# A separate, compressed attention tail for the last group, with retimed neighbouring steps and reused tile tags

A Trainium2 kernel in Tile, reviewed for correctness before it was run.

## The reference

~~~python
import numpy as np
import jax
import jax.numpy as jnp
def _softmax(x, axis=-1):
    return jax.nn.softmax(x, axis=axis)
def _gelu(x):
    return jax.nn.gelu(x, approximate=True)
def _silu(x):
    return jax.nn.silu(x)
def _sigmoid(x):
    return jax.nn.sigmoid(x)
def _layernorm(x, axis=-1, eps=1e-5):
    m = jnp.mean(x, axis=axis, keepdims=True)
    v = jnp.var(x, axis=axis, keepdims=True)
    return (x - m) / jnp.sqrt(v + eps)
def _scatter_add(tgt, idx, src, axis=0):
    return tgt.at[idx].add(src)
def _segment_sum(src, seg, n):
    return jax.ops.segment_sum(src, seg, n)
kernel_name = 'mk_adj_resnorm_d2_adj_512_7682bf'
def setup_inputs(seed: int = 0):
    np.random.seed(seed)
    _w = jnp.asarray
    def _rec_inputs():
        import jax
        import jax.numpy as jnp
        _gk = jax.random.key(seed)
        x = 7.22e-05 + 1 * jax.random.normal(jax.random.fold_in(_gk, 1), (128, 128, 512), jnp.float32)
        _a = jax.random.bernoulli(jax.random.fold_in(_gk, 2), 0.125, (128, 128))
        _a = jnp.logical_or(_a, jnp.swapaxes(_a, -1, -2))
        _a = jnp.logical_or(_a, jnp.eye(128, dtype=bool))
        _af = _a.astype(jnp.float32)
        adj = _af
        return x, adj
    x, adj = _rec_inputs()
    def _L0_gnn_setup():
        import jax, jax.numpy as jnp
        import numpy as np
        B, N, D = (8, 2048, 512)
        key = jax.random.key(seed)
        k1, k2, k3, k4, k5 = jax.random.split(key, 5)
        neuron_states = jax.random.normal(k1, (B, N, D), dtype=jnp.float32)
        adjacency = jax.random.randint(k2, (N, N), 0, 2).astype(jnp.float32)
        scale = 1.0 / np.sqrt(D)
        Wq = jax.random.normal(k3, (D, D), dtype=jnp.float32) * scale
        Wk = jax.random.normal(k4, (D, D), dtype=jnp.float32) * scale
        Wv = jax.random.normal(k5, (D, D), dtype=jnp.float32) * scale
        return {'neuron_states': neuron_states, 'adjacency': adjacency, 'Wq': Wq, 'Wk': Wk, 'Wv': Wv}
    _L0_gnn_all = _L0_gnn_setup()
    _L0_gnn_in = {k: v for k, v in _L0_gnn_all.items() if k in ('Wq', 'Wk', 'Wv', )}
    del _L0_gnn_all
    def _L1_gnn_setup():
        import jax, jax.numpy as jnp
        import numpy as np
        B, N, D = (4, 2048, 512)
        H, HD = (8, 64)
        key = jax.random.key(seed)
        ks = jax.random.split(key, 6)
        x = jax.random.normal(ks[0], (B, N, D), dtype=jnp.float32)
        adj = (jax.random.uniform(ks[1], (N, N)) < 0.1).astype(jnp.float32)
        adj = jnp.maximum(adj, jnp.eye(N, dtype=jnp.float32))
        s = 0.02
        Wq = jax.random.normal(ks[2], (D, H * HD), dtype=jnp.float32) * s
        Wk = jax.random.normal(ks[3], (D, H * HD), dtype=jnp.float32) * s
        Wv = jax.random.normal(ks[4], (D, H * HD), dtype=jnp.float32) * s
        bq = jnp.zeros((H * HD,), dtype=jnp.float32)
        bk = jnp.zeros((H * HD,), dtype=jnp.float32)
        bv = jnp.zeros((H * HD,), dtype=jnp.float32)
        return {'x': x, 'adj': adj, 'Wq': Wq, 'bq': bq, 'Wk': Wk, 'bk': bk, 'Wv': Wv, 'bv': bv}
    _L1_gnn_all = _L1_gnn_setup()
    _L1_gnn_in = {k: v for k, v in _L1_gnn_all.items() if k in ('Wq', 'bq', 'Wk', 'bk', 'Wv', 'bv', )}
    del _L1_gnn_all
    return {
        "x": x,
        "adj": adj,
        "L0_gnn_Wq": _L0_gnn_in["Wq"],
        "L0_gnn_Wk": _L0_gnn_in["Wk"],
        "L0_gnn_Wv": _L0_gnn_in["Wv"],
        "L1_gnn_Wq": _L1_gnn_in["Wq"],
        "L1_gnn_bq": _L1_gnn_in["bq"],
        "L1_gnn_Wk": _L1_gnn_in["Wk"],
        "L1_gnn_bk": _L1_gnn_in["bk"],
        "L1_gnn_Wv": _L1_gnn_in["Wv"],
        "L1_gnn_bv": _L1_gnn_in["bv"],
    }
def reference(x, adj, L0_gnn_Wq, L0_gnn_Wk, L0_gnn_Wv, L1_gnn_Wq, L1_gnn_bq, L1_gnn_Wk, L1_gnn_bk, L1_gnn_Wv, L1_gnn_bv):
    import jax
    import jax.numpy as jnp
    def _L0_gnn_ref(neuron_states, adjacency, Wq, Wk, Wv):
        import jax, jax.numpy as jnp
        import numpy as np
        B, N, D = (8, 2048, 512)
        q = jnp.einsum('bnd,ed->bne', neuron_states, Wq)
        k = jnp.einsum('bnd,ed->bne', neuron_states, Wk)
        v = jnp.einsum('bnd,ed->bne', neuron_states, Wv)
        rel = jnp.einsum('bnd,bmd->bnm', q, k)
        rel = adjacency.T[None, :, :] * rel
        rel = rel / jnp.linalg.norm(rel, axis=2, keepdims=True)
        return jnp.einsum('bnm,bmd->bnd', rel, v)
    def _L1_gnn_ref(x, adj, Wq, bq, Wk, bk, Wv, bv):
        import jax, jax.numpy as jnp
        import numpy as np
        B, N, D = (4, 2048, 512)
        H, HD = (8, 64)
        b, n, _ = x.shape
        q = (x @ Wq + bq).reshape(b, n, H, HD)
        k = (x @ Wk + bk).reshape(b, n, H, HD)
        v = (x @ Wv + bv).reshape(b, n, H, HD)
        scores = jnp.einsum('bihd,bjhd->bhij', q, k) / jnp.sqrt(jnp.float32(HD))
        mask = jnp.where(adj == 0, jnp.float32(-1000000000.0), jnp.float32(0.0))
        scores = scores + mask[None, None, :, :]
        weights = jax.nn.softmax(scores, axis=-1)
        out = jnp.einsum('bhij,bjhd->bihd', weights, v)
        return out.reshape(b, n, H * HD)
    x = _layernorm(x + _L0_gnn_ref(x, adj, L0_gnn_Wq, L0_gnn_Wk, L0_gnn_Wv), axis=-1)
    x = _layernorm(x + _L1_gnn_ref(x, adj, L1_gnn_Wq, L1_gnn_bq, L1_gnn_Wk, L1_gnn_bk, L1_gnn_Wv, L1_gnn_bv), axis=-1)
    return x
~~~

## The kernel before

This version passed the check below.

~~~python
from contextlib import ExitStack
import concourse.bass as bass
import concourse.tile as tile
from concourse import mybir
from concourse._compat import with_exitstack
F32 = mybir.dt.float32
AF = mybir.ActivationFunctionType
ALU = mybir.AluOpType
AX = mybir.AxisListType
EPS = 1e-5
NEG = -1e9
@with_exitstack
def kernel_body(
    ctx: ExitStack,
    tc: tile.TileContext,
    x: bass.AP,
    adj: bass.AP,
    wq0: bass.AP,
    wk0: bass.AP,
    wv0: bass.AP,
    wq1: bass.AP,
    bq1: bass.AP,
    wk1: bass.AP,
    bk1: bass.AP,
    wv1: bass.AP,
    bv1: bass.AP,
    out: bass.AP,
):
    nc = tc.nc
    B, N, D = x.shape
    P = 128
    H, HD = 8, 64
    G = 4
    NG = B // G
    C = D // P
    HF = D // 2
    assert N == P and D == H * HD and B % G == 0 and G * N == D
    const = ctx.enter_context(tc.tile_pool(name="const", bufs=1))
    one = ctx.enter_context(tc.tile_pool(name="one", bufs=1))
    two = ctx.enter_context(tc.tile_pool(name="two", bufs=2))
    xpool = ctx.enter_context(tc.tile_pool(name="xpool", bufs=2))
    small = ctx.enter_context(tc.tile_pool(name="small", bufs=4))
    dram = ctx.enter_context(tc.tile_pool(name="dram", bufs=2, space=bass.MemoryType.DRAM))
    ps_a = ctx.enter_context(tc.tile_pool(name="ps_a", bufs=2, space=bass.MemoryType.PSUM))
    ps_b = ctx.enter_context(tc.tile_pool(name="ps_b", bufs=1, space=bass.MemoryType.PSUM))
    ps_s = ctx.enter_context(tc.tile_pool(name="ps_s", bufs=1, space=bass.MemoryType.PSUM))
    ps_m = ctx.enter_context(tc.tile_pool(name="ps_m", bufs=2, space=bass.MemoryType.PSUM))
    Q = 32
    A = P // Q
    def chunked(w):
        return w.rearrange("(c p) e -> p c e", p=P)
    def big(tag, name):
        return one.tile([P, C, D], F32, tag=tag, name=name)
    wq_s = big("yT", "wq0_s")
    nc.sync.dma_start(wq_s, chunked(wq0))
    wk_s = big("v0", "wk0_s")
    nc.sync.dma_start(wk_s, chunked(wk0))
    X, XL = {}, {}
    def load(g, h):
        X[g, h] = xpool.tile([P, 2, D], F32, tag="x", name=f"x_{g}_{h}")
        b0 = g * G + 2 * h
        nc.sync.dma_start(X[g, h], x[b0:b0 + 2].rearrange("b n d -> n b d"))
    def load_staged(g, h, src=None):
        b0 = g * G + 2 * h
        src, tag = (x[b0:b0 + 2], "x") if src is None else (src, "h")
        XL[g, h] = two.tile([P, 2, A, C, Q], F32, tag="xl", name=f"xl_{tag}{g}_{h}")
        t = XL[g, h].rearrange("p b a c r -> p (b a) (c r)")
        rows = src.rearrange("b (a s) d -> s (b a) d", s=Q)
        for q in range(A):
            nc.sync.dma_start(t[q * Q:(q + 1) * Q], rows[:, :, q * P:(q + 1) * P])
    for h in range(2):
        load_staged(0, h)
    wv_s = one.tile([P, 2, 2, A, C, Q], F32, tag="tx1", name="wv0_s")
    for q in range(A):
        nc.sync.dma_start(wv_s[q * Q:(q + 1) * Q].rearrange("p h b a c r -> p (h b a) (c r)"),
                          wv0[:, q * P:(q + 1) * P].rearrange("(a s) d -> s a d", s=Q))
    adj_sb = const.tile([P, N], F32, name="adj_sb")
    nc.sync.dma_start(adj_sb, adj)
    for h in range(2):
        load(0, h)
    raw = {}
    for name, w, tag in (("q", wq1, "qT"), ("k", wk1, "kT"), ("v", wv1, "x1T")):
        raw[name] = big(tag, f"w{name}1_s")
        for q in range(A):
            nc.sync.dma_start(raw[name][q * Q:(q + 1) * Q],
                              w[q * P:(q + 1) * P].rearrange("(c r) e -> r c e", r=Q))
    b1 = {}
    for name, b in (("q", bq1), ("k", bk1)):
        b1[name] = const.tile([P, C], F32, name=f"b{name}1_sb")
        nc.sync.dma_start(b1[name], b.rearrange("(c p) -> p c", p=P))
    bv_b = const.tile([P, D], F32, name="bv_b")
    nc.sync.dma_start(bv_b, bass.AP(tensor=bv1.tensor, offset=bv1.offset, ap=[[0, P], [1, D]]))
    ones = const.tile([P, 1], F32, name="ones")
    nc.vector.memset(ones, 1.0)
    mhalf = const.tile([P, G], F32, name="mhalf")
    nc.vector.memset(mhalf, -0.5)
    mask = const.tile([P, D], F32, name="mask")
    for a in range(H // 2):
        nc.vector.tensor_scalar(mask.rearrange("p (q a r) -> p q a r", q=A, a=H // 2)[:, :, a, :],
                                adj_sb.rearrange("p (q r) -> p q r", q=A), 0.0, NEG, op0=ALU.is_equal, op1=ALU.mult)
    wc = {n: const.tile([P, 7, 2, HF], F32, name=f"wc_{n}") for n in ("m", "v0", "q", "k", "v1")}
    def weight_sums(t, a21, eng):
        eng.tensor_tensor(t[:, 4], a21, t[:, 3], op=ALU.add)
        eng.tensor_tensor(t[:, 5], t[:, 4], t[:, 0], op=ALU.subtract)
        eng.tensor_tensor(t[:, 6], t[:, 0], a21, op=ALU.subtract)
        eng.tensor_tensor(t[:, 2], t[:, 1], t[:, 5], op=ALU.subtract)
    def place(t, a21, dc, e, src, copy):
        if dc >= 2:
            dst = t[:, 3 if e else 1, dc - 2]
        else:
            dst = a21[:, dc] if e else t[:, 0, dc]
        copy(dst, src)
    def quadrants(t):
        return t.rearrange("p (q c r) -> p c q r", q=A, c=C)
    m21 = two.tile([P, 2, HF], F32, tag="w", name="m21")
    wq_p = one.tile([P, C, C, A, Q], F32, tag="v1", name="wq0_p")
    for ec in range(C):
        copy = nc.scalar.copy if ec % 2 else nc.vector.tensor_copy
        copy(wq_p[:, ec], quadrants(wq_s[:, ec]))
    for dc in range(C):
        p = ps_a.tile([P, D], F32, tag="a", name=f"pM_{dc}")
        for ec in range(C):
            nc.tensor.matmul(p, wq_p[:, ec, dc].rearrange("p q r -> p (q r)"), quadrants(wk_s[:, ec]),
                             start=(ec == 0), stop=(ec == C - 1))
        for e in range(2):
            place(wc["m"], m21, dc, e, p[:, e * HF:(e + 1) * HF], nc.scalar.copy if e else nc.vector.tensor_copy)
    v21 = two.tile([P, 2, HF], F32, tag="w", name="v21")
    for h in range(2):
        for dh in range(2):
            dst = wc["v0"][:, 3 if h else 1] if dh else v21 if h else wc["v0"][:, 0]
            nc.vector.transpose(dst.rearrange("p c (t s) -> p c t s", s=Q),
                                wv_s[:, h, :, :, 2 * dh:2 * dh + 2, :].rearrange("p b a c r -> p c (b a) r"))
    def layer1_weights(name, key):
        w, t = raw[name], wc[key]
        nc.gpsimd.tensor_copy(t[:, 0], w[:, 0:2, 0:HF])
        nc.gpsimd.tensor_copy(t[:, 1], w[:, 2:4, 0:HF])
        nc.gpsimd.tensor_copy(t[:, 3], w[:, 2:4, HF:D])
        weight_sums(t, w[:, 0:2, HF:D], nc.gpsimd)
    XT, TX, YT, V0, REL, X1T, TX1, QT, KT, V1 = ({} for _ in range(10))
    SOFT = {}
    def transpose_quarter(dst, g, h, dh):
        nc.vector.transpose(quarter(dst, dh, h).rearrange("p c (t s) -> p c t s", s=Q),
                            XL[g, h][:, :, :, 2 * dh:2 * dh + 2, :].rearrange("p b a c r -> p c (b a) r"))
    def quarter(t, dh, th):
        return t[:, 2 * dh:2 * dh + 2, 2 * th:2 * th + 2, :].rearrange("p c b n -> p c (b n)")
    def token_sums(t, xT, dh):
        if dh == 0:
            nc.vector.tensor_tensor(t[:, 0], quarter(xT, 0, 1), quarter(xT, 0, 0), op=ALU.subtract)
        else:
            nc.vector.tensor_tensor(t[:, 1], quarter(xT, 1, 1), t[:, 0], op=ALU.subtract)
            nc.gpsimd.tensor_tensor(t[:, 2], quarter(xT, 1, 1), quarter(xT, 0, 1), op=ALU.subtract)
            nc.gpsimd.tensor_tensor(t[:, 3], quarter(xT, 1, 0), t[:, 1], op=ALU.subtract)
    def x_transpose(g, dh, h):
        if dh == 0 and h == 0:
            XT[g] = one.tile([P, C, G, P], F32, tag="xT", name=f"xT_{g}")
            TX[g] = one.tile([P, 4, 2, HF], F32, tag="tx", name=f"tx_{g}")
        transpose_quarter(XT[g], g, h, dh)
        if h:
            token_sums(TX[g], XT[g], dh)
    X1D, WD = {}, {}
    def x1_spill(g, h):
        X1D[g, h] = dram.tile([2, P, D], F32, tag="x1d", name=f"x1d_{g}_{h}", bufs=6)
        nc.sync.dma_start(X1D[g, h].rearrange("b n d -> n b d"), X[g, h])
    def x1_stage(g, h):
        load_staged(g, h, X1D[g, h])
    def x1_transpose(g, dh, h):
        if dh == 0 and h == 0:
            X1T[g] = one.tile([P, C, G, P], F32, tag="x1T", name=f"x1T_{g}")
            TX1[g] = one.tile([P, 4, 2, HF], F32, tag="tx1", name=f"tx1_{g}")
        transpose_quarter(X1T[g], g, h, dh)
        if h:
            token_sums(TX1[g], X1T[g], dh)
    def graph(g, b):
        return X[g, b // 2][:, b % 2, :]
    class Projection:
        def __init__(self, kind, g):
            self.kind, self.g = kind, g
            self.name = f"{kind}_{g}"
            self.w = wc[kind]
            self.wide = kind in ("v0", "v1")
        def begin(self):
            k, g = self.kind, self.g
            if k in ("m", "v0"):
                self.xT, self.t = XT[g], TX[g]
            else:
                self.xT, self.t = X1T[g], TX1[g]
            if k == "m":
                YT[g] = self.y = one.tile([P, C, G, P], F32, tag="yT", name=f"yT_{g}")
            elif k == "q":
                QT[g] = self.y = one.tile([P, C, G, P], F32, tag="qT", name=f"qT_{g}")
            elif k == "k":
                KT[g] = self.y = one.tile([P, C, G, P], F32, tag="kT", name=f"kT_{g}")
            elif k == "v0":
                V0[g] = self.y = one.tile([P, G, D], F32, tag="v0", name=f"v0_{g}")
            else:
                V1[g] = self.y = one.tile([P, G, D], F32, tag="v1", name=f"v1_{g}")
            self.s = one.tile([P, 3, 2, HF], F32, tag="s", name=f"s_{self.name}")
        def out(self, eh, th):
            if self.wide:
                return self.y[:, 2 * th:2 * th + 2, eh * HF:(eh + 1) * HF]
            return quarter(self.y, eh, th)
        def product(self, i, bank, start):
            b = {1: (0, 0), 2: (1, 0), 3: (1, 1)}.get(i)
            x_ = quarter(self.xT, *b) if b else self.t[:, {5: 0, 6: 1, 7: 2, 4: 3}[i]]
            w_ = self.w[:, i - 1]
            for m in range(2):
                for k in range(2):
                    l, r = (x_, w_) if self.wide else (w_, x_)
                    nc.tensor.matmul(bank[:, m, :], l[:, k, m * P:(m + 1) * P], r[:, k, :],
                                     start=start and m == 0 and k == 0, stop=(m == 1 and k == 1),
                                     skip_group_check=True)
        def empty(self, dst, bank, eh):
            k = self.kind
            if k in ("m", "v0", "v1"):
                nc.scalar.copy(dst, bank)
            else:
                for m in range(2):
                    nc.scalar.activation(dst[:, m], bank[:, m], AF.Identity,
                                         bias=b1[k][:, 2 * eh + m:2 * eh + m + 1])
        def add(self, eh, th, bank, s):
            nc.vector.tensor_tensor(self.out(eh, th), bank, self.s[:, s], op=ALU.add)
        def step(self, i):
            if i == 1:
                self.begin()
                self.a = ps_a.tile([P, 2, HF], F32, tag="a", name=f"pa_{self.name}")
                self.product(1, self.a, True)
                self.empty(self.s[:, 0], self.a, 0)
            elif i == 5:
                self.b = ps_b.tile([P, 2, HF], F32, tag="b", name=f"pb_{self.name}")
                self.product(5, self.b, True)
                self.empty(self.s[:, 1], self.b, 1)
            elif i == 2:
                d = ps_b.tile([P, 2, HF], F32, tag="d", name=f"pd_{self.name}")
                self.product(2, d, True)
                self.add(0, 0, d, 0)
            elif i == 6:
                self.product(6, self.a, False)
                self.empty(self.s[:, 2], self.a, 0)
            elif i == 3:
                self.product(3, self.b, False)
                self.add(0, 1, self.b, 2)
            elif i == 7:
                self.product(7, self.a, False)
                self.add(1, 1, self.a, 1)
            elif i == 4:
                self.product(4, self.a, False)
                self.empty(self.out(1, 0), self.a, 1)
    def l0_score(g, b):
        if b == 0:
            REL[g] = (one.tile([P, G, P], F32, tag="rel", name=f"rel_{g}"),
                      one.tile([P, G, P], F32, tag="sq", name=f"sq_{g}"))
        rel, sq = REL[g]
        p = ps_m.tile([P, P], F32, tag="m", name=f"pst_{g}_{b}")
        for dc in range(C):
            nc.tensor.matmul(p, XT[g][:, dc, b, :], YT[g][:, dc, b, :], start=(dc == 0), stop=(dc == C - 1))
        nc.vector.tensor_tensor(rel[:, b], p, adj_sb, op=ALU.mult)
        nc.gpsimd.tensor_tensor(sq[:, b], rel[:, b], rel[:, b], op=ALU.mult)
    RN, ST = {}, {}
    def l0_norm(g):
        _, sq = REL[g]
        pn = ps_m.tile([P, G], F32, tag="m", name=f"pn_{g}")
        for b in range(G):
            nc.tensor.matmul(pn[:, b:b + 1], sq[:, b, :], ones, start=True, stop=True)
        ss = small.tile([P, G], F32, tag="ss", name=f"ss_{g}")
        nc.vector.tensor_copy(ss, pn)
        RN[g] = small.tile([P, G], F32, tag="rn", name=f"rn_{g}")
        nc.gpsimd.tensor_tensor(RN[g], ss, mhalf, op=ALU.pow)
        ST[g] = small.tile([P, G, 2], F32, tag="stats", name=f"st0_{g}")
    def statistics(h, stats, b, tag):
        bs = small.tile([P, 6], F32, tag="bs", name=f"bs_{tag}")
        nc.vector.bn_stats(bs, h)
        nc.vector.bn_aggr(stats[:, b, :], bs)
    def inverse_std(stats, n, tag):
        ve = small.tile([P, G], F32, tag="ve", name=f"ve_{tag}")
        nc.gpsimd.tensor_scalar(ve[:, :n], stats[:, :n, 1], EPS, None, op0=ALU.add)
        rstd = small.tile([P, G], F32, tag="rstd", name=f"rstd_{tag}")
        nc.gpsimd.tensor_tensor(rstd[:, :n], ve[:, :n], mhalf[:, :n], op=ALU.pow)
        return rstd
    def shift(stats, rstd, n, tag):
        nm = small.tile([P, G], F32, tag="nm", name=f"nm_{tag}")
        nc.gpsimd.tensor_scalar(nm[:, :n], stats[:, :n, 0], -1.0, None, op0=ALU.mult)
        sh = small.tile([P, G], F32, tag="sh", name=f"sh_{tag}")
        nc.gpsimd.tensor_tensor(sh[:, :n], nm[:, :n], rstd[:, :n], op=ALU.mult)
        return sh
    def normalized(h, b, rstd, sh):
        nc.scalar.activation(h, h, AF.Identity, bias=sh[:, b:b + 1], scale=rstd[:, b:b + 1])
    def l0_out(g, b):
        p = ps_m.tile([P, D], F32, tag="m", name=f"po0_{g}_{b}")
        nc.tensor.matmul(p, REL[g][0][:, b, :], V0[g][:, b, :], start=True, stop=True)
        h = graph(g, b)
        nc.vector.scalar_tensor_tensor(h, p, RN[g][:, b:b + 1], h, op0=ALU.mult, op1=ALU.add)
        statistics(h, ST[g], b, f"0_{g}_{b}")
    def l0_rstd(g):
        rstd = inverse_std(ST[g], G, f"0_{g}")
        RN[g] = rstd, shift(ST[g], rstd, G, f"0_{g}")
    def l0_layernorm(g, b):
        normalized(graph(g, b), b, *RN[g])
    def attn_scores(g, b):
        p = ps_s.tile([P, 2, A, H // 2, Q], F32, tag="s", name=f"ps_{g}_{b}")
        for a in range(H // 2):
            for s in range(2):
                r = slice(s * HD, (s + 1) * HD)
                nc.tensor.matmul(p[:, s, :, a, :], QT[g][r, a, b, :], KT[g][r, a, b, :], start=True, stop=True)
        w = two.tile([P, 2, A, H // 2, Q], F32, tag="w", name=f"w_{g}_{b}")
        nc.vector.scalar_tensor_tensor(w.rearrange("p s q a r -> p s (q a r)"),
                                       p.rearrange("p s q a r -> p s (q a r)"), HD ** -0.5,
                                       mask[:, None, :].to_broadcast([P, 2, D]), op0=ALU.mult, op1=ALU.add)
        nmax = small.tile([P, H], F32, tag="nmax", name=f"nmax_{g}_{b}")
        sums = small.tile([P, H], F32, tag="sums", name=f"sums_{g}_{b}")
        SOFT[g, b] = [w, nmax, sums]
    def attn_max(g, b):
        w, nmax, _ = SOFT[g, b]
        for s in range(2):
            nc.vector.tensor_reduce(nmax[:, s * (H // 2):(s + 1) * (H // 2)], w[:, s].rearrange("p q a r -> p a q r"),
                                    axis=AX.XY, op=ALU.max, negate=True)
    def attn_exp(g, b, i0):
        w, nmax, sums = SOFT[g, b]
        for i in (i0, i0 + 1):
            s, a = divmod(i, H // 2)
            nc.scalar.activation(w[:, s, :, a, :], w[:, s, :, a, :], AF.Exp, bias=nmax[:, i:i + 1],
                                 accum_out=sums[:, i:i + 1])
    def attn_spill(g, b, s):
        if s == 0:
            WD[g, b] = dram.tile([P, A, 2, H // 2 * Q], F32, tag="wd", name=f"wd_{g}_{b}")
        nc.sync.dma_start(WD[g, b][:, :, s], SOFT[g, b][0][:, s].rearrange("p q a r -> p q (a r)"))
    def attn_stage(g, b):
        wl = one.tile([P, A, H, Q], F32, tag="wl", name=f"wl_{g}_{b}")
        SOFT[g, b][0] = wl
        rows = WD.pop((g, b)).rearrange("(a s) q t f -> s a q (t f)", s=Q)
        for q in range(A):
            nc.sync.dma_start(wl[q * Q:(q + 1) * Q].rearrange("p a i r -> p a (i r)"), rows[:, :, q, :])
    def attn_transpose(g, b):
        wT = one.tile([P, H, A, Q], F32, tag="wT", name=f"wT_{g}_{b}")
        nc.vector.transpose(wT, SOFT[g, b][0].rearrange("p a i r -> p i a r"))
        SOFT[g, b][0] = wT
    OD = {}
    def attn_out(g, b):
        wT, _, sums = SOFT.pop((g, b))
        p = ps_m.tile([P, H // 2, P], F32, tag="m", name=f"po1_{g}_{b}")
        for a in range(H // 2):
            for s in range(2):
                h = 2 * a + s
                nc.tensor.matmul(p[s * HD:(s + 1) * HD, a, :], V1[g][:, b, h * HD:(h + 1) * HD],
                                 wT[:, s * (H // 2) + a].rearrange("p q t -> p (q t)"), start=True, stop=True)
        oT = one.tile([P, A, H // 2, Q], F32, tag="oT", name=f"oT_{g}_{b}")
        nc.vector.transpose(oT.rearrange("p q a r -> p a q r"), p.rearrange("p a (q t) -> p a q t", t=Q))
        rs = small.tile([P, 2, 2, H // 2], F32, tag="rs", name=f"rs_{g}_{b}")
        nc.vector.reciprocal(rs, sums.rearrange("p (s a) -> p s a", s=2)[:, :, None, :].to_broadcast([P, 2, 2, H // 2]))
        SOFT[g, b] = oT, rs
    def attn_back(g, b):
        OD[g, b] = dram.tile([P, A, D // A], F32, tag="od", name=f"od_{g}_{b}")
        rows = OD[g, b].rearrange("(q t) f d -> t f q d", t=Q)
        for f in range(A):
            nc.sync.dma_start(rows[:, f], SOFT[g, b][0][f * Q:(f + 1) * Q].rearrange("p q a r -> p q (a r)"))
    def attn_rows(g, b):
        o = two.tile([P, A, H // 2, Q], F32, tag="o", name=f"o_{g}_{b}")
        nc.sync.dma_start(o.rearrange("p f a r -> p (f a r)"), OD.pop((g, b)).rearrange("p f d -> p (f d)"))
        xr = two.tile([P, D], F32, tag="xr", name=f"xr_{g}_{b}")
        nc.sync.dma_start(xr, X1D[g, b // 2][b % 2])
        SOFT[g, b] = o, xr, SOFT[g, b][1]
    def attn_sum(g, b):
        o, xr, rs = SOFT[g, b]
        f = o.rearrange("p f a r -> p (f a) r")
        nc.vector.tensor_tensor(f, f, rs.rearrange("p s y a -> p (s y a)")[:, :, None].to_broadcast([P, A * H // 2, Q]),
                                op=ALU.mult)
        nc.gpsimd.tensor_tensor(xr, xr, bv_b, op=ALU.add)
        nc.gpsimd.tensor_tensor(o, o, xr.rearrange("p (a f r) -> p f a r", a=H // 2, f=A), op=ALU.add)
        SOFT[g, b] = o
    def attn_stats(g, b):
        o = SOFT.pop((g, b))
        stats = small.tile([P, 1, 2], F32, tag="stats1", name=f"st1_{g}_{b}")
        statistics(o.rearrange("p f a r -> p (f a r)"), stats, 0, f"1_{g}_{b}")
        rstd = inverse_std(stats, 1, f"1_{g}_{b}")
        SOFT[g, b] = o, rstd, shift(stats, rstd, 1, f"1_{g}_{b}")
    def attn_store(g, b):
        o, rstd, sh = SOFT.pop((g, b))
        y = two.tile([P, D], F32, tag="y", name=f"y_{g}_{b}")
        nc.scalar.activation(y.rearrange("p (a f r) -> p f a r", a=H // 2, f=A), o, AF.Identity,
                             bias=sh[:, 0:1], scale=rstd[:, 0:1])
        nc.sync.dma_start(out[g * G + b], y)
    R = 35
    dense, short = {}, {}
    def at(r, k, f, *a):
        short.setdefault(R * r + k, []).append((f, a))
    for r in range(-1, NG):
        todo = [("m", r + 1), ("v0", r + 1), ("q", r), ("k", r), ("v1", r)]
        for j, (kind, g) in enumerate(todo):
            if not 0 <= g < NG:
                continue
            pr = Projection(kind, g)
            for k, i in ((0, 1), (1, 5), (3, 6), (4, 2), (5, 3), (6, 7), (9, 4)):
                dense[R * r + 7 * j + k] = (pr, i)
    halves = [(dh, h) for dh in range(2) for h in range(2)]
    for g in range(NG):
        for h in range(2):
            if g:
                at(g - 2, 12, load_staged, g, h)
                at(g - 1, 12 + 4 * h, load, g, h)
            at(g - 1, 29 + h, x1_spill, g, h)
            at(g - 1, 30 + 2 * h, x1_stage, g, h)
        for k, (dh, h) in zip((24, 25, 27, 28), halves):
            at(g - 2, k, x_transpose, g, dh, h)
        for b in range(G):
            at(g - 1, 11 + b, l0_score, g, b)
            at(g - 1, 19 + 2 * b, l0_out, g, b)
            at(g - 1, 27 + b // 2, l0_layernorm, g, b)
        at(g - 1, 16, l0_norm, g)
        at(g - 1, 26, l0_rstd, g)
        for k, (dh, h) in zip((1, 2, 4, 5) if g else (8, 9, 11, 12), halves):
            at(g, k, x1_transpose, g, dh, h)
        for b in range(G):
            s = 32 + 7 * b
            at(g, s, attn_scores, g, b)
            at(g, s + 1, attn_max, g, b)
            for i in range(4):
                at(g, s + 2 + i, attn_exp, g, b, 2 * i)
            at(g, s + 4, attn_spill, g, b, 0)
            at(g, s + 6, attn_spill, g, b, 1)
            at(g, s + 7, attn_stage, g, b)
            at(g, s + 12, attn_transpose, g, b)
            at(g, s + 13, attn_out, g, b)
            at(g, s + 14, attn_back, g, b)
            at(g, s + 16, attn_rows, g, b)
            at(g, s + 18, attn_sum, g, b)
            at(g, s + 20, attn_stats, g, b)
            at(g, s + 22, attn_store, g, b)
    with tc.manual_schedule():
        for k in range(min(short), -R):
            for f, a in short.get(k, ()):
                f(*a)
        weight_sums(wc["m"], m21, nc.vector)
        weight_sums(wc["v0"], v21, nc.vector)
        for name, key in (("q", "q"), ("k", "k"), ("v", "v1")):
            layer1_weights(name, key)
        for k in range(-R, max(short) + 1):
            for f, a in short.get(k, ()):
                f(*a)
            if k in dense:
                pr, i = dense[k]
                pr.step(i)
_INS = ["x", "adj", "L0_gnn_Wq", "L0_gnn_Wk", "L0_gnn_Wv", "L1_gnn_Wq", "L1_gnn_bq",
        "L1_gnn_Wk", "L1_gnn_bk", "L1_gnn_Wv", "L1_gnn_bv"]
_OUTS = [((128, 128, 512), "float32")]
def kernel(**inputs):
    import numpy as _np
    import concourse.bacc as _bacc
    import concourse.tile as _tile
    from concourse import mybir as _mybir
    from concourse.bass_utils import run_bass_kernel_spmd as _run
    nc = _bacc.Bacc("TRN2", target_bir_lowering=False, num_devices=1)
    arrays, args = {}, []
    for name in _INS:
        a = _np.ascontiguousarray(inputs[name])
        arrays[f"in_{name}_dram"] = a
        args.append(nc.dram_tensor(f"in_{name}_dram", a.shape, _mybir.dt.from_np(a.dtype), kind="ExternalInput").ap())
    for i, (shape, dtype) in enumerate(_OUTS):
        dt = _mybir.dt.from_np(_np.dtype(dtype))
        args.append(nc.dram_tensor(f"out_{i}_dram", shape, dt, kind="ExternalOutput").ap())
    with _tile.TileContext(nc) as tc:
        kernel_body(tc, *args)
    r = _run(nc, [arrays], core_ids=[0])
    got = tuple(r.results[0][f"out_{i}_dram"] for i in range(len(_OUTS)))
    return got[0]
~~~

## The change

The last group has no following group to overlap with, so the change gives it a shorter path. Its projections start at the beginning of the round. Its attention weights are transposed on the tensor engine with an identity instead of going through DRAM, and its output rows are finished in natural layout. It borrows tags that are idle by then (`xT`, `tx`, `yT`, `v0`, `x1T`, `tx1`) so that the work can move earlier, and the group before it is packed more tightly.

~~~diff
--- before.py
+++ after.py
@@ -1,8 +1,9 @@
 from contextlib import ExitStack
 import concourse.bass as bass
 import concourse.tile as tile
 from concourse import mybir
+from concourse.masks import make_identity
 from concourse._compat import with_exitstack
 F32 = mybir.dt.float32
 AF = mybir.ActivationFunctionType
 ALU = mybir.AluOpType
@@ -89,12 +90,16 @@
         b1[name] = const.tile([P, C], F32, name=f"b{name}1_sb")
         nc.sync.dma_start(b1[name], b.rearrange("(c p) -> p c", p=P))
     bv_b = const.tile([P, D], F32, name="bv_b")
     nc.sync.dma_start(bv_b, bass.AP(tensor=bv1.tensor, offset=bv1.offset, ap=[[0, P], [1, D]]))
+    ident = const.tile([P, P], F32, name="ident")
+    make_identity(nc, ident)
     ones = const.tile([P, 1], F32, name="ones")
     nc.vector.memset(ones, 1.0)
     mhalf = const.tile([P, G], F32, name="mhalf")
     nc.vector.memset(mhalf, -0.5)
+    maskp = const.tile([P, N], F32, name="maskp")
+    nc.vector.tensor_scalar(maskp, adj_sb, 0.0, NEG, op0=ALU.is_equal, op1=ALU.mult)
     mask = const.tile([P, D], F32, name="mask")
     for a in range(H // 2):
         nc.vector.tensor_scalar(mask.rearrange("p (q a r) -> p q a r", q=A, a=H // 2)[:, :, a, :],
                                 adj_sb.rearrange("p (q r) -> p q r", q=A), 0.0, NEG, op0=ALU.is_equal, op1=ALU.mult)
@@ -164,10 +169,10 @@
     def x1_stage(g, h):
         load_staged(g, h, X1D[g, h])
     def x1_transpose(g, dh, h):
         if dh == 0 and h == 0:
-            X1T[g] = one.tile([P, C, G, P], F32, tag="x1T", name=f"x1T_{g}")
-            TX1[g] = one.tile([P, 4, 2, HF], F32, tag="tx1", name=f"tx1_{g}")
+            X1T[g] = one.tile([P, C, G, P], F32, tag="x1T" if g < NG - 1 else "xT", name=f"x1T_{g}")
+            TX1[g] = one.tile([P, 4, 2, HF], F32, tag="tx1" if g < NG - 1 else "tx", name=f"tx1_{g}")
         transpose_quarter(X1T[g], g, h, dh)
         if h:
             token_sums(TX1[g], X1T[g], dh)
     def graph(g, b):
@@ -186,15 +191,15 @@
                 self.xT, self.t = X1T[g], TX1[g]
             if k == "m":
                 YT[g] = self.y = one.tile([P, C, G, P], F32, tag="yT", name=f"yT_{g}")
             elif k == "q":
-                QT[g] = self.y = one.tile([P, C, G, P], F32, tag="qT", name=f"qT_{g}")
+                QT[g] = self.y = one.tile([P, C, G, P], F32, tag="qT" if g < NG - 1 else "yT", name=f"qT_{g}")
             elif k == "k":
                 KT[g] = self.y = one.tile([P, C, G, P], F32, tag="kT", name=f"kT_{g}")
             elif k == "v0":
                 V0[g] = self.y = one.tile([P, G, D], F32, tag="v0", name=f"v0_{g}")
             else:
-                V1[g] = self.y = one.tile([P, G, D], F32, tag="v1", name=f"v1_{g}")
+                V1[g] = self.y = one.tile([P, G, D], F32, tag="v1" if g < NG - 1 else "v0", name=f"v1_{g}")
             self.s = one.tile([P, 3, 2, HF], F32, tag="s", name=f"s_{self.name}")
         def out(self, eh, th):
             if self.wide:
                 return self.y[:, 2 * th:2 * th + 2, eh * HF:(eh + 1) * HF]
@@ -377,14 +382,62 @@
         y = two.tile([P, D], F32, tag="y", name=f"y_{g}_{b}")
         nc.scalar.activation(y.rearrange("p (a f r) -> p f a r", a=H // 2, f=A), o, AF.Identity,
                              bias=sh[:, 0:1], scale=rstd[:, 0:1])
         nc.sync.dma_start(out[g * G + b], y)
+    LT = {}
+    def last_scores(g, b):
+        p = ps_s.tile([P, 2, H // 2, P], F32, tag="s", name=f"ps_{g}_{b}")
+        for a in range(H // 2):
+            for s in range(2):
+                r = slice(s * HD, (s + 1) * HD)
+                nc.tensor.matmul(p[:, s, a, :], QT[g][r, a, b, :], KT[g][r, a, b, :], start=True, stop=True)
+        w = two.tile([P, H, P], F32, tag="w", name=f"w_{g}_{b}")
+        nc.vector.scalar_tensor_tensor(w, p.rearrange("p s a j -> p (s a) j"), HD ** -0.5,
+                                       maskp[:, None, :].to_broadcast([P, H, P]), op0=ALU.mult, op1=ALU.add)
+        nmax = small.tile([P, H], F32, tag="nmax", name=f"nmax_{g}_{b}")
+        nc.vector.tensor_reduce(nmax, w, axis=AX.X, op=ALU.max, negate=True)
+        sums = small.tile([P, H], F32, tag="sums", name=f"sums_{g}_{b}")
+        xr = two.tile([P, D], F32, tag="xr", name=f"xr_{g}_{b}")
+        nc.sync.dma_start(xr, X1D[g, b // 2][b % 2])
+        nc.gpsimd.tensor_tensor(xr, xr, bv_b, op=ALU.add)
+        SOFT[g, b] = w, nmax, sums, xr
+    def last_exp(g, b, s):
+        w, nmax, sums, _ = SOFT[g, b]
+        for i in range(s * (H // 2), (s + 1) * (H // 2)):
+            nc.scalar.activation(w[:, i, :], w[:, i, :], AF.Exp, bias=nmax[:, i:i + 1], accum_out=sums[:, i:i + 1])
+    def last_transpose(g, b, s):
+        if b % 2 == 0 and s == 0:
+            LT[b // 2] = one.tile([P, 2, H, P], F32, tag="tx1" if b else "x1T", name=f"wT_{g}_{b}")
+        p = ps_m.tile([P, H // 2, P], F32, tag="m", name=f"pwT_{g}_{b}_{s}")
+        for a in range(H // 2):
+            nc.tensor.transpose(p[:, a, :], SOFT[g, b][0][:, s * (H // 2) + a, :], ident)
+        nc.vector.tensor_copy(LT[b // 2][:, b % 2, s * (H // 2):(s + 1) * (H // 2), :], p)
+    def last_out(g, b):
+        _, _, sums, xr = SOFT.pop((g, b))
+        rs = small.tile([P, H], F32, tag="rs", name=f"rs_{g}_{b}")
+        nc.vector.reciprocal(rs.rearrange("p (a s) -> p s a", s=2), sums.rearrange("p (s a) -> p s a", s=2))
+        p = ps_b.tile([P, H, HD], F32, tag="d", name=f"po1_{g}_{b}")
+        for h in range(H):
+            nc.tensor.matmul(p[:, h, :], LT[b // 2][:, b % 2, h % 2 * (H // 2) + h // 2, :],
+                             V1[g][:, b, h * HD:(h + 1) * HD], start=True, stop=True)
+        o = two.tile([P, D], F32, tag="o", name=f"o_{g}_{b}")
+        nc.vector.tensor_tensor(o.rearrange("p (h e) -> p h e", h=H), p,
+                                rs[:, :, None].to_broadcast([P, H, HD]), op=ALU.mult)
+        nc.vector.tensor_tensor(o, o, xr, op=ALU.add)
+        stats = small.tile([P, 1, 2], F32, tag="stats1", name=f"st1_{g}_{b}")
+        statistics(o, stats, 0, f"1_{g}_{b}")
+        SOFT[g, b] = o, stats, inverse_std(stats, 1, f"1_{g}_{b}")
+    def last_store(g, b):
+        o, stats, rstd = SOFT.pop((g, b))
+        nc.vector.tensor_scalar(o, o, stats[:, 0, 0:1], rstd[:, 0:1], op0=ALU.subtract, op1=ALU.mult)
+        nc.sync.dma_start(out[g * G + b], o)
     R = 35
     dense, short = {}, {}
     def at(r, k, f, *a):
         short.setdefault(R * r + k, []).append((f, a))
     for r in range(-1, NG):
-        todo = [("m", r + 1), ("v0", r + 1), ("q", r), ("k", r), ("v1", r)]
+        todo = [("m", r + 1), ("v0", r + 1)] if r < NG - 1 else []
+        todo += [("q", r), ("k", r), ("v1", r)]
         for j, (kind, g) in enumerate(todo):
             if not 0 <= g < NG:
                 continue
             pr = Projection(kind, g)
@@ -395,22 +448,34 @@
         for h in range(2):
             if g:
                 at(g - 2, 12, load_staged, g, h)
                 at(g - 1, 12 + 4 * h, load, g, h)
-            at(g - 1, 29 + h, x1_spill, g, h)
-            at(g - 1, 30 + 2 * h, x1_stage, g, h)
+        last = g == NG - 1
+        for h in range(2):
+            at(g - 1, (25 if last else 29) + h, x1_spill, g, h)
+            at(g - 1, (26 if last else 30) + 2 * h, x1_stage, g, h)
         for k, (dh, h) in zip((24, 25, 27, 28), halves):
             at(g - 2, k, x_transpose, g, dh, h)
         for b in range(G):
             at(g - 1, 11 + b, l0_score, g, b)
-            at(g - 1, 19 + 2 * b, l0_out, g, b)
-            at(g - 1, 27 + b // 2, l0_layernorm, g, b)
+            at(g - 1, (18, 19, 21, 22)[b] if last else 19 + 2 * b, l0_out, g, b)
+            at(g - 1, (24 if last else 27) + b // 2, l0_layernorm, g, b)
         at(g - 1, 16, l0_norm, g)
-        at(g - 1, 26, l0_rstd, g)
-        for k, (dh, h) in zip((1, 2, 4, 5) if g else (8, 9, 11, 12), halves):
+        at(g - 1, 23 if last else 26, l0_rstd, g)
+        for k, (dh, h) in zip((8, 9, 11, 12) if g == 0 else (-4, -3, -2, -1) if last else (1, 2, 4, 5), halves):
             at(g, k, x1_transpose, g, dh, h)
         for b in range(G):
-            s = 32 + 7 * b
+            if last:
+                s = 18 + 3 * b
+                at(g, s, last_scores, g, b)
+                at(g, s + 2, last_exp, g, b, 0)
+                at(g, s + 3, last_exp, g, b, 1)
+                at(g, s + 4, last_transpose, g, b, 0)
+                at(g, s + 5, last_transpose, g, b, 1)
+                at(g, s + 6, last_out, g, b)
+                at(g, s + 8, last_store, g, b)
+                continue
+            s = (32, 36, 41, 45)[b] if g == NG - 2 else 32 + 7 * b
             at(g, s, attn_scores, g, b)
             at(g, s + 1, attn_max, g, b)
             for i in range(4):
                 at(g, s + 2 + i, attn_exp, g, b, 2 * i)
~~~

## The check

The check is the build for the chip, then a run in the instruction-level simulator with its race detector on. The run must end, and the outputs must be finite and agree with the reference within bounds. The ways it can end:

A. it passes
B. a data race: two accesses to the same memory (SBUF, PSUM or DRAM) that nothing orders, a PSUM bank conflict among them
C. a semaphore race: a wait that different increments can meet, or an increment or clear that is not ordered with a wait and can change what the wait sees
D. deadlock or hang: instructions wait on each other for ever, whether the build finds the cycle, the simulator stops, or the run times out
E. NaN or inf turns up in an output or on the way
F. wrong values: finite, but they differ from the reference by more than the check allows
G. a read of memory that was never written or still holds another tile's data, or an access out of bounds
H. the build refuses the kernel: no space, an operand or instruction that the hardware rules do not allow, or a check of the builder such as low-precision accumulation
I. the chip stops the program with an error

## The review, before the run

Times below are ticks from the start of round 30, so round 31 starts at 35. Within a tick the short steps run in append order (group 30 before group 31), then the dense step.

**What an inversion means here.** The old kernel already traces a first write before the previous holder's last read. `TX1[g]` is written on Vector at tick 2 of round g, and the dense step of the same tick then reads `TX1[g-1][:,3]` on PE. That version passed, so a slot wait on another engine's later instruction is legal. The question is whether the waits close a cycle, taking each engine in code order under `tc.manual_schedule()`.

**Borrowed tags, safe.**
- `xT`: last read at 16, X1T[31] first written at 31.
- `tx`: last read at 16, written at 32.
- `yT`: last read at 14, QT[31] written at 39.
- `v0`: last read at 22, V1[31] written at 53.
- `kT`: last read at 45, written at 46.
- `x1T` and `tx1`: last read by 37, LT written at 57 and 63.

**Data order, safe.** QT[31] is complete at 44 and KT[31] at 51, before `last_scores` at 53. V1[31] is complete at 58, before `last_out` at 59. Layernorm (24, 25), spill (25, 26), stage (26, 28) and transpose (31 to 34) are in order.

**PSUM, safe.** The tags still fill eight banks. `po1` takes `d` from 59, after the last projection used it at 53. The per-head `start=True` matmuls write disjoint columns and do not accumulate across heads.

**SBUF, safe.** The total is about 205 KiB per partition. `ident` and `maskp` add 1 KiB, which stays under the roughly 208 KiB that the Trainium skill's SBUF page gives as usable.

**`wl`, one buffer.** Group 30 starts at 32, 36, 41, 45. `attn_stage(30,1)` is at 43 and `attn_transpose(30,0)` at 44; likewise 52 against 53. SP waits on a later Vector instruction that needs nothing further from SP, so this resolves.

**`w`, `sums`, `rs`, `rstd`, `y`.** Each is released before its slot is needed again.

**`xr` and `o`, two buffers each, least trusted.** Groups 30 and 31 now interleave in both tags.
- `xr` first writes, all SP DMAs: (30,0)@48, (30,1)@52, (31,0)@53, (31,1)@56, (30,2)@57, (31,2)@59, (30,3)@61, (31,3)@62. Each group 31 tile lives six ticks, until `last_out`.
- `o` first writes: (30,2)@57, (31,0)@59, (30,3)@61, (31,1)@62.

The DMA for `xr(30,2)` at 57 waits for `last_out(31,0)` on Vector at 59, which can run. `xr(31,2)` then takes the slot that Pool frees in `attn_sum(30,2)`.

At tick 61, `attn_rows(30,3)` is traced before `last_store(31,0)`, and both issue on `nc.sync`.
1. `o(30,3)` needs a slot. `o(31,0)` is freed only by `nc.sync.dma_start(out[g * G + b], o)`, which is behind it on SP. It therefore waits for `attn_store(30,2)` on Scalar at 63 and takes that slot.
2. The next SP instruction loads `xr(30,3)`. The slots hold `xr(31,1)` and `xr(31,2)`, so it waits for `nc.vector.tensor_tensor(o, o, xr, op=ALU.add)` in `last_out(31,1)` at 62.
3. Before that add, Vector must write `o(31,1)`. The `o` slots hold `o(30,3)`, which needs `xr(30,3)` before it can finish, and `o(31,0)`, whose store is on SP behind the blocked `xr(30,3)` load.

SP waits for Vector and Vector waits for SP. If `o(31,1)` took the slot freed at 63 first, `o(30,3)` would wait for stores behind itself on SP, so the cycle stays. Only reordering SP's DMAs could avoid it, and a manual schedule should not do that.

**Layout and numerics, safe.** Head h = 2a+s maps to slot s·4+a in `sums` and LT, and `rs` is rearranged to head order. `bv_b` is added once, to `xr`. The final (o − mean)·rstd is the layernorm.

Chances: A 10, B 2, C 1, D 79, E 0.5, F 2, G 1, H 4, I 0.5.
Forecast: D

## The result

The version deadlocked.

~~~text
DeadlockException: Deadlock detected!
Tile o_31_1_19993 (needed by I-19994, InstTensorTensor from kernel.py::423) is waiting for a slot of tag 'o' of pool 'two' (bufs=2); all of that tag's slots are held by o_30_3_19966, o_31_0_19916.
Tile xr_30_3_19968 (needed by I-19969, InstDMACopy from kernel.py::364) is waiting for a slot of tag 'xr' of pool 'two' (bufs=2); all of that tag's slots are held by xr_31_1_19850, xr_31_2_19945.
If the tiles on a line above must be live at the same time, raise bufs= for their tag or give some of them another tag.
  line 524, in kernel: with _tile.TileContext(nc) as tc:
~~~

## The repair

A later version passed the same check. Against the failing version:

~~~diff
--- before.py
+++ after.py
@@ -396,8 +396,13 @@
         nmax = small.tile([P, H], F32, tag="nmax", name=f"nmax_{g}_{b}")
         nc.vector.tensor_reduce(nmax, w, axis=AX.X, op=ALU.max, negate=True)
         sums = small.tile([P, H], F32, tag="sums", name=f"sums_{g}_{b}")
-        xr = two.tile([P, D], F32, tag="xr", name=f"xr_{g}_{b}")
-        nc.sync.dma_start(xr, X1D[g, b // 2][b % 2])
+        if b == 0:
+            LT["x"] = one.tile([P, G, D], F32, tag="qT", name=f"xr_{g}")
+            for h in range(2):
+                nc.sync.dma_start(LT["x"][:, 2 * h:2 * h + 2, :], X1D[g, h].rearrange("b n d -> n b d"))
+        if b % 2 == 0:
+            LT["o", b] = LT["o", b + 1] = two.tile([P, 2, D], F32, tag="xl", name=f"o_{g}_{b}")
+        xr = LT["x"][:, b, :]
         nc.gpsimd.tensor_tensor(xr, xr, bv_b, op=ALU.add)
         SOFT[g, b] = w, nmax, sums, xr
     def last_exp(g, b, s):
@@ -419,7 +424,7 @@
         for h in range(H):
             nc.tensor.matmul(p[:, h, :], LT[b // 2][:, b % 2, h % 2 * (H // 2) + h // 2, :],
                              V1[g][:, b, h * HD:(h + 1) * HD], start=True, stop=True)
-        o = two.tile([P, D], F32, tag="o", name=f"o_{g}_{b}")
+        o = LT["o", b][:, b % 2, :]
         nc.vector.tensor_tensor(o.rearrange("p (h e) -> p h e", h=H), p,
                                 rs[:, :, None].to_broadcast([P, H, HD]), op=ALU.mult)
         nc.vector.tensor_tensor(o, o, xr, op=ALU.add)
~~~

## Which parts matter

Each of these was run through the same check:

- only the part of the repair at lines 399 to 400 (from `xr = two.tile([P, D], F32, tag="xr", name=f"xr_{g}_{b}")`) of the failing version: passed the check

## Why

The fault is in the buffering of `xr` and `o`. Each has two slots in pool `two`, and groups 30 and 31 draw on both tags in an interleaved order. `last_scores` takes `xr` and `last_out` releases it six ticks later. In group 30 an `xr` tile lives only two ticks, from `attn_rows` to `attn_sum`.

Ticks below count from the start of round 30. With NG = 32 and R = 35, group 31 gains 35. `attn_rows(30,b)` falls on 48, 52, 57, 61. `last_scores(31,b)` falls on 53, 56, 59, 62, `last_out` six later and `last_store` eight later. Within a tick, group 30's steps are appended first.

**Who holds the `xr` slots.**
- `xr(31,0)` is first written at 53 and `xr(31,1)` at 56.
- `xr(30,2)`, at 57, takes the slot that `last_out(31,0)` frees at 59.
- `xr(31,2)`, at 59, takes the slot that `attn_sum(30,2)` frees.
- The holders are then `xr(31,1)` and `xr(31,2)`, as in the message.

**Who holds the `o` slots.**
- `o(31,0)` is first written at 59.
- `o(30,3)`, at 61, takes the slot that `attn_store(30,2)` frees at 63.
- These are the two holders in the message.

**The cycle, in code order.**
1. Tick 61, SP: `attn_rows(30,3)` issues the load of `xr(30,3)`.
2. Tick 61, SP, after it: `last_store(31,0)` issues `nc.sync.dma_start(out[g * G + b], o)`, the last read of `o(31,0)`.
3. Tick 62, Vector: `last_out(31,1)` first writes `o(31,1)` with the multiply.
4. Tick 62, Vector, next: `nc.vector.tensor_tensor(o, o, xr, op=ALU.add)` is the last read of `xr(31,1)`.

Step 1 waits for step 4, because `xr(31,1)` gives the earliest slot. Step 4 stands behind step 3 on Vector. Step 3 waits for step 2, since the other holder, `o(30,3)`, still needs `xr(30,3)`. Step 2 stands behind step 1 on SP. The two lines of the message are steps 3 and 1.

The `o` wait looks back to a release traced earlier, which is ordinary. The `xr` wait looks forward to a release traced later, and that closes the loop.

**The repair.** The part at lines 399 to 400 passed alone, so it is sufficient. It replaces group 31's four `xr` tiles with one tile on tag `qT`, loaded by two DMAs at `b == 0`.

Tag `qT` is idle by then. QT[31] uses `yT`, and QT[30] is last read by `attn_scores(30,3)` at 45, before the first write at 53. `[P, G, D]` is also the size that `qT` already had.

Tag `xr` then serves only group 30 at the end. `xr(30,3)` at 61 needs the slot of `xr(30,1)`, which `attn_sum(30,1)` frees at 54. SP reaches the store of `o(31,0)`, and Vector gets its slot. The waiting edge itself is gone, so this is a cure and not a silenced check.

The change of `o` to `LT["o", b]` in `last_out` was not needed. In the passing part the `xl` tile is created but never written, so it takes no slot. By the same trace, moving only group 31's `o` would remove the wait of step 3 and might also break the cycle (not run). Raising `bufs` for either tag, as the message suggests, is also not run. The evidence does not say whether the `o` change gains time.

## On a chip

The build stops, so no program exists to load. A program with these waits would be expected to hang, because the Trainium skill's page "The Big Picture" gives each engine its own instruction stream joined to the others only by semaphores, and its page "DMA: Bandwidth & Descriptors" puts a DMA's semaphore wait on the issuing sequencer, which would hold back the store behind it. That is inferred from those pages and the code; no chip run is shown.

## The review in hindsight

The review was right in letter and cause. The deciding step was to list the first writes of `xr` and `o` for both groups in one sequence of ticks, and then to notice that at tick 61 "`attn_rows(30,3)` is traced before `last_store(31,0)`, and both issue on `nc.sync`".

From there it named the holders `xr(31,1)` and `xr(31,2)`, and `o(30,3)` and `o(31,0)`. Those are the four holders the tool reports, with the same two waiters.

It also did not treat every forward wait as a fault. It cited the `TX1` inversion in the version that passed, and asked only whether the waits close a cycle. That kept it from flagging `wl`, or the wait of `xr(30,2)` for `last_out(31,0)`, both of which resolve.

The line on `w`, `sums`, `rs`, `rstd` and `y` gives no numbers, but counting the ticks confirms it. One count is off without consequence: `xT` is last read at 14, by `l0_score(31,3)`, and not at 16. The argument about the deadlock has no flaw.

## What to carry to other kernels

When a change gives one trip of a software pipeline its own schedule, list the first writes and last reads of every shared tag across the old and new paths in one code-ordered sequence, with the engine of each. Under `tc.manual_schedule()`, a slot wait on a release traced later is harmless only if that release does not depend on anything queued behind the waiter. Look especially at tags whose tiles now live longer, and at loads and stores issued in order from one engine: here, moving the new path's tiles of one of the two entangled tags to an idle buffer was enough.
